# Causal masking of the layer-0 diagonal score blocks moved from PE accumulation to a GpSimd select on the probabilities

A Trainium2 kernel in raw Bass, reviewed for correctness before it was run.

## The reference

~~~python
import numpy as np
import jax
import jax.numpy as jnp
def _softmax(x, axis=-1):
    return jax.nn.softmax(x, axis=axis)
def _gelu(x):
    return jax.nn.gelu(x, approximate=True)
def _silu(x):
    return jax.nn.silu(x)
def _sigmoid(x):
    return jax.nn.sigmoid(x)
def _layernorm(x, axis=-1, eps=1e-05):
    m = jnp.mean(x, axis=axis, keepdims=True)
    v = jnp.var(x, axis=axis, keepdims=True)
    return (x - m) / jnp.sqrt(v + eps)
def _scatter_add(tgt, idx, src, axis=0):
    return tgt.at[idx].add(src)
def _segment_sum(src, seg, n):
    return jax.ops.segment_sum(src, seg, n)
kernel_name = 'mk_adaln_d2_jaxref_r8_84080a'
def setup_inputs(seed: int=0):
    np.random.seed(seed)
    _w = jnp.asarray
    def _L0_attn_setup():
        import jax, jax.numpy as jnp
        import numpy as np
        D_MODEL = 256
        NUM_HEADS = 16
        HEAD_DIM = D_MODEL // NUM_HEADS
        SCALE = HEAD_DIM ** (-0.5)
        ALPHA = 1.0
        key = jax.random.key(seed)
        ks = jax.random.split(key, 9)
        B, T = (2, 256)
        s = 0.02
        w = lambda k: jax.random.normal(k, (D_MODEL, D_MODEL), jnp.float32) * s
        b = lambda k: jax.random.normal(k, (D_MODEL,), jnp.float32) * s
        return {'x': jax.random.normal(ks[0], (B, T, D_MODEL), jnp.float32), 'q_w': w(ks[1]), 'q_b': b(ks[2]), 'k_w': w(ks[3]), 'k_b': b(ks[4]), 'v_w': w(ks[5]), 'v_b': b(ks[6]), 'o_w': w(ks[7]), 'o_b': b(ks[8])}
    _L0_attn_in = _L0_attn_setup()
    def _L0_ffn_setup():
        import jax, jax.numpy as jnp
        import numpy as np
        HIDDEN = 256
        INTER = 704
        B, S = (2, 256)
        def _ternary(key, shape):
            return jax.random.randint(key, shape, -1, 2).astype(jnp.float32)
        key = jax.random.key(seed)
        ks = jax.random.split(key, 7)
        x = jax.random.normal(ks[0], (B, S, HIDDEN), dtype=jnp.float32)
        gate_w = _ternary(ks[1], (INTER, HIDDEN))
        up_w = _ternary(ks[2], (INTER, HIDDEN))
        down_w = _ternary(ks[3], (HIDDEN, INTER))
        gate_s = jax.random.uniform(ks[4], (INTER,), minval=0.01, maxval=0.1, dtype=jnp.float32)
        up_s = jax.random.uniform(ks[5], (INTER,), minval=0.01, maxval=0.1, dtype=jnp.float32)
        down_s = jax.random.uniform(ks[6], (HIDDEN,), minval=0.01, maxval=0.1, dtype=jnp.float32)
        return {'x': x, 'gate_w': gate_w, 'up_w': up_w, 'down_w': down_w, 'gate_s': gate_s, 'up_s': up_s, 'down_s': down_s}
    _L0_ffn_in = _L0_ffn_setup()
    _L0_c = _w((lambda *s: np.random.randn(*s).astype(np.float32) * 0.05)(1, 256))
    _L0_wmod = _w((lambda *s: np.random.randn(*s).astype(np.float32) * 0.05)(256, 6 * 256) * 256 ** (-0.5))
    def _L1_attn_setup():
        import jax, jax.numpy as jnp
        import numpy as np
        EMBED_DIM = 256
        NUM_HEADS = 16
        HEAD_DIM = EMBED_DIM // NUM_HEADS
        SCALE = EMBED_DIM ** (-0.5)
        key = jax.random.key(seed)
        ks = jax.random.split(key, 9)
        d = EMBED_DIM
        s = 1.0 / np.sqrt(d)
        inp = {'x': jax.random.normal(ks[0], (2, 256, d), dtype=jnp.float32), 'wq': jax.random.uniform(ks[1], (d, d), jnp.float32, -s, s), 'bq': jnp.zeros((d,), jnp.float32), 'wk': jax.random.uniform(ks[2], (d, d), jnp.float32, -s, s), 'bk': jnp.zeros((d,), jnp.float32), 'wv': jax.random.uniform(ks[3], (d, d), jnp.float32, -s, s), 'bv': jnp.zeros((d,), jnp.float32), 'wo': jax.random.uniform(ks[4], (d, d), jnp.float32, -s, s), 'bo': jnp.zeros((d,), jnp.float32)}
        return inp
    _L1_attn_in = _L1_attn_setup()
    def _L1_ffn_setup():
        import jax, jax.numpy as jnp
        import numpy as np
        HIDDEN = 256
        N_EXPERTS = 8
        N_SHARED = 2
        TOP_K = 2
        MOE_FF = 176
        SHARED_FF = N_SHARED * MOE_FF
        SCALE = 2.5
        BATCH, SEQ = (2, 128)
        key = jax.random.key(seed)
        ks = jax.random.split(key, 8)
        s = 0.02
        return {'hidden_states': jax.random.normal(ks[0], (BATCH, SEQ, HIDDEN), jnp.float32), 'gate_w': jax.random.normal(ks[1], (N_EXPERTS, HIDDEN), jnp.float32) * s, 'shared_wg': jax.random.normal(ks[2], (SHARED_FF, HIDDEN), jnp.float32) * s, 'shared_wu': jax.random.normal(ks[3], (SHARED_FF, HIDDEN), jnp.float32) * s, 'shared_wd': jax.random.normal(ks[4], (HIDDEN, SHARED_FF), jnp.float32) * s, 'exp_wg': jax.random.normal(ks[5], (N_EXPERTS, MOE_FF, HIDDEN), jnp.float32) * s, 'exp_wu': jax.random.normal(ks[6], (N_EXPERTS, MOE_FF, HIDDEN), jnp.float32) * s, 'exp_wd': jax.random.normal(ks[7], (N_EXPERTS, HIDDEN, MOE_FF), jnp.float32) * s}
    _L1_ffn_in = _L1_ffn_setup()
    _L1_c = _w((lambda *s: np.random.randn(*s).astype(np.float32) * 0.05)(1, 256))
    _L1_wmod = _w((lambda *s: np.random.randn(*s).astype(np.float32) * 0.05)(256, 6 * 256) * 256 ** (-0.5))
    _d = {'L0_attn_x': _L0_attn_in['x'], 'L0_attn_q_w': _L0_attn_in['q_w'], 'L0_attn_q_b': _L0_attn_in['q_b'], 'L0_attn_k_w': _L0_attn_in['k_w'], 'L0_attn_k_b': _L0_attn_in['k_b'], 'L0_attn_v_w': _L0_attn_in['v_w'], 'L0_attn_v_b': _L0_attn_in['v_b'], 'L0_attn_o_w': _L0_attn_in['o_w'], 'L0_attn_o_b': _L0_attn_in['o_b'], 'L0_ffn_gate_w': _L0_ffn_in['gate_w'], 'L0_ffn_up_w': _L0_ffn_in['up_w'], 'L0_ffn_down_w': _L0_ffn_in['down_w'], 'L0_ffn_gate_s': _L0_ffn_in['gate_s'], 'L0_ffn_up_s': _L0_ffn_in['up_s'], 'L0_ffn_down_s': _L0_ffn_in['down_s'], 'L0_c': _L0_c, 'L0_wmod': _L0_wmod, 'L1_attn_wq': _L1_attn_in['wq'], 'L1_attn_bq': _L1_attn_in['bq'], 'L1_attn_wk': _L1_attn_in['wk'], 'L1_attn_bk': _L1_attn_in['bk'], 'L1_attn_wv': _L1_attn_in['wv'], 'L1_attn_bv': _L1_attn_in['bv'], 'L1_attn_wo': _L1_attn_in['wo'], 'L1_attn_bo': _L1_attn_in['bo'], 'L1_ffn_gate_w': _L1_ffn_in['gate_w'], 'L1_ffn_shared_wg': _L1_ffn_in['shared_wg'], 'L1_ffn_shared_wu': _L1_ffn_in['shared_wu'], 'L1_ffn_shared_wd': _L1_ffn_in['shared_wd'], 'L1_ffn_exp_wg': _L1_ffn_in['exp_wg'], 'L1_ffn_exp_wu': _L1_ffn_in['exp_wu'], 'L1_ffn_exp_wd': _L1_ffn_in['exp_wd'], 'L1_c': _L1_c, 'L1_wmod': _L1_wmod}
    _x0 = _d['L0_attn_x']
    _d['L0_attn_x'] = jax.random.normal(jax.random.fold_in(jax.random.key(seed), 1), (1, 2048, 256), dtype=_x0.dtype)
    del _x0
    return _d
def reference(L0_attn_x, L0_attn_q_w, L0_attn_q_b, L0_attn_k_w, L0_attn_k_b, L0_attn_v_w, L0_attn_v_b, L0_attn_o_w, L0_attn_o_b, L0_ffn_gate_w, L0_ffn_up_w, L0_ffn_down_w, L0_ffn_gate_s, L0_ffn_up_s, L0_ffn_down_s, L0_c, L0_wmod, L1_attn_wq, L1_attn_bq, L1_attn_wk, L1_attn_bk, L1_attn_wv, L1_attn_bv, L1_attn_wo, L1_attn_bo, L1_ffn_gate_w, L1_ffn_shared_wg, L1_ffn_shared_wu, L1_ffn_shared_wd, L1_ffn_exp_wg, L1_ffn_exp_wu, L1_ffn_exp_wd, L1_c, L1_wmod):
    def _L0_attn_ref(x, q_w, q_b, k_w, k_b, v_w, v_b, o_w, o_b):
        import jax, jax.numpy as jnp
        import numpy as np
        D_MODEL = 256
        NUM_HEADS = 16
        HEAD_DIM = D_MODEL // NUM_HEADS
        SCALE = HEAD_DIM ** (-0.5)
        ALPHA = 1.0
        B, T, D = x.shape
        H, HD = (NUM_HEADS, HEAD_DIM)
        def proj_split(w, bias):
            y = x @ w.T + bias
            return y.reshape(B, T, H, HD).transpose(0, 2, 1, 3).reshape(B * H, T, HD)
        Q = proj_split(q_w, q_b)
        K = proj_split(k_w, k_b)
        V = proj_split(v_w, v_b)
        S = jnp.einsum('hid,hjd->hij', K, Q) * SCALE
        idx = jnp.arange(T)
        delta = idx[:, None] - idx[None, :]
        decay = jnp.where(delta < 0, 0.0, -delta.astype(jnp.float32) ** ALPHA)
        S = jnp.where(delta < 0, -jnp.inf, S) + decay
        C = jax.nn.softmax(S, axis=-1)
        attn = jnp.einsum('hij,hjd->hid', C, V)
        attn = attn.reshape(B, H, T, HD).transpose(0, 2, 1, 3).reshape(B, T, D)
        return attn @ o_w.T + o_b
    def _L0_ffn_ref(x, gate_w, up_w, down_w, gate_s, up_s, down_s):
        import jax, jax.numpy as jnp
        import numpy as np
        HIDDEN = 256
        INTER = 704
        B, S = (2, 256)
        def _ternary(key, shape):
            return jax.random.randint(key, shape, -1, 2).astype(jnp.float32)
        b, s, h = x.shape
        xf = x.reshape(b * s, h)
        g = jnp.einsum('th,ih->ti', xf, gate_w) * gate_s
        u = jnp.einsum('th,ih->ti', xf, up_w) * up_s
        hdn = jax.nn.silu(g) * u
        out = jnp.einsum('ti,hi->th', hdn, down_w) * down_s
        return out.reshape(b, s, -1)
    def _L1_attn_ref(x, wq, bq, wk, bk, wv, bv, wo, bo):
        import jax, jax.numpy as jnp
        import numpy as np
        EMBED_DIM = 256
        NUM_HEADS = 16
        HEAD_DIM = EMBED_DIM // NUM_HEADS
        SCALE = EMBED_DIM ** (-0.5)
        b, t, d = x.shape
        h, hd = (NUM_HEADS, HEAD_DIM)
        q = (x @ wq + bq).reshape(b, t, h, hd).transpose(0, 2, 1, 3)
        k = (x @ wk + bk).reshape(b, t, h, hd).transpose(0, 2, 1, 3)
        v = (x @ wv + bv).reshape(b, t, h, hd).transpose(0, 2, 1, 3)
        scores = jnp.einsum('bhqd,bhkd->bhqk', q, k) * SCALE
        probs = jax.nn.softmax(scores, axis=-1)
        attn = jnp.einsum('bhqk,bhkd->bhqd', probs, v)
        attn = attn.transpose(0, 2, 1, 3).reshape(b, t, d)
        return attn @ wo + bo
    def _L1_ffn_ref(hidden_states, gate_w, shared_wg, shared_wu, shared_wd, exp_wg, exp_wu, exp_wd):
        import jax, jax.numpy as jnp
        import numpy as np
        HIDDEN = 256
        N_EXPERTS = 8
        N_SHARED = 2
        TOP_K = 2
        MOE_FF = 176
        SHARED_FF = N_SHARED * MOE_FF
        SCALE = 2.5
        BATCH, SEQ = (2, 128)
        B, S, D = hidden_states.shape
        T = B * S
        xf = hidden_states.reshape(T, D)
        scores = jax.nn.sigmoid(xf @ gate_w.T)
        topk_w, topk_idx = jax.lax.top_k(scores, TOP_K)
        topk_w = topk_w / (topk_w.sum(axis=-1, keepdims=True) + 1e-20)
        topk_w = topk_w * SCALE
        shared_out = jax.nn.silu(xf @ shared_wg.T) * (xf @ shared_wu.T) @ shared_wd.T
        h = jax.nn.silu(jnp.einsum('td,efd->etf', xf, exp_wg)) * jnp.einsum('td,efd->etf', xf, exp_wu)
        all_out = jnp.einsum('etf,edf->etd', h, exp_wd)
        picked = all_out[topk_idx, jnp.arange(T)[:, None]]
        routed_out = (topk_w[..., None] * picked).sum(axis=1)
        return (shared_out + routed_out).reshape(B, S, D)
    x = L0_attn_x
    mod = (_silu(L0_c) @ L0_wmod).reshape(L0_c.shape[0], 6, 1, -1)
    sa, ca, ga, sb, cb, gb = (mod[:, 0], mod[:, 1], mod[:, 2], mod[:, 3], mod[:, 4], mod[:, 5])
    ga = (2 * (ga >= 0) - 1) * jnp.maximum(jnp.abs(ga), 0.25)
    gb = (2 * (gb >= 0) - 1) * jnp.maximum(jnp.abs(gb), 0.25)
    h = _layernorm(x, axis=-1) * (1 + ca) + sa
    x = x + ga * _L0_attn_ref(h, L0_attn_q_w, L0_attn_q_b, L0_attn_k_w, L0_attn_k_b, L0_attn_v_w, L0_attn_v_b, L0_attn_o_w, L0_attn_o_b)
    h = _layernorm(x, axis=-1) * (1 + cb) + sb
    x = x + gb * _L0_ffn_ref(h, L0_ffn_gate_w, L0_ffn_up_w, L0_ffn_down_w, L0_ffn_gate_s, L0_ffn_up_s, L0_ffn_down_s)
    mod = (_silu(L1_c) @ L1_wmod).reshape(L1_c.shape[0], 6, 1, -1)
    sa, ca, ga, sb, cb, gb = (mod[:, 0], mod[:, 1], mod[:, 2], mod[:, 3], mod[:, 4], mod[:, 5])
    ga = (2 * (ga >= 0) - 1) * jnp.maximum(jnp.abs(ga), 0.25)
    gb = (2 * (gb >= 0) - 1) * jnp.maximum(jnp.abs(gb), 0.25)
    h = _layernorm(x, axis=-1) * (1 + ca) + sa
    x = x + ga * _L1_attn_ref(h, L1_attn_wq, L1_attn_bq, L1_attn_wk, L1_attn_bk, L1_attn_wv, L1_attn_bv, L1_attn_wo, L1_attn_bo)
    h = _layernorm(x, axis=-1) * (1 + cb) + sb
    x = x + gb * _L1_ffn_ref(h, L1_ffn_gate_w, L1_ffn_shared_wg, L1_ffn_shared_wu, L1_ffn_shared_wd, L1_ffn_exp_wg, L1_ffn_exp_wu, L1_ffn_exp_wd)
    return x
_drawn_inputs = setup_inputs
def setup_inputs(seed=0):
    import zlib
    import numpy as np
    out = dict(_drawn_inputs(seed))
    spreads = {'L1_attn_bq': (0.0, 0.8),
     'L1_attn_bk': (0.0, 0.8),
     'L1_attn_bv': (0.0, 0.504),
     'L1_attn_bo': (0.0, 0.334)}
    factors = {'L0_attn_q_w': 8.0,
     'L0_attn_q_b': 8.0,
     'L0_attn_k_w': 8.0,
     'L0_attn_k_b': 8.0,
     'L0_attn_v_w': 3.22,
     'L0_attn_v_b': 8.0,
     'L0_attn_o_w': 3.212,
     'L0_attn_o_b': 8.0,
     'L1_attn_wq': 8.0,
     'L1_attn_wk': 8.0,
     'L1_attn_wv': 8.0,
     'L1_attn_wo': 3.795,
     'L1_ffn_gate_w': 8.0,
     'L1_ffn_shared_wg': 8.0,
     'L1_ffn_shared_wu': 8.0,
     'L1_ffn_shared_wd': 8.0,
     'L1_ffn_exp_wg': 8.0,
     'L1_ffn_exp_wu': 8.0,
     'L1_ffn_exp_wd': 8.0}
    for name, (base, spread) in spreads.items():
        noise = np.random.default_rng([zlib.crc32(name.encode()), seed]).standard_normal(out[name].shape)
        drawn = base * np.exp(spread * noise) if base else spread * noise
        out[name] = jnp.asarray(drawn.astype(out[name].dtype))
    for name, factor in factors.items():
        out[name] = (out[name] * factor).astype(out[name].dtype)
    return out
~~~

## The kernel before

This version passed the check below.

Parts that the change does not touch are left out, as marked.

~~~python
from contextlib import ExitStack
import numpy as np
import concourse.bass as bass
from concourse import mybir
F32 = mybir.dt.float32
F16 = mybir.dt.float16
BF16 = mybir.dt.bfloat16
ALU = mybir.AluOpType
ACT = mybir.ActivationFunctionType
AX = mybir.AxisListType
P = 128
T = 2048
D = 256
KD = D // P
NT = T // P
CH = 512
NCH = T // CH
TPC = CH // P
H = 16
HD = D // H
HG = 4
NG = H // HG
HP = HG // 2
NU = NCH * NG
GF = HG * HD
VW = HD + 1
ROW_PARTS = (0, 0, 1)
COL_PARTS = (0, 1, 0)
C0 = 2
M0 = C0 + HD * len(ROW_PARTS)
KM = M0
KS = M0 + 2
BIG = 2048.0
LEAD = 6
SCALES = (HD ** -0.5, D ** -0.5)
EPS = 1e-5
NE = 8
FE = 176
F0 = 704
F1 = NE * FE + 2 * FE
FS = (F0, F1)
NC = tuple(-(-f // P) for f in FS)
RC = NE * FE // P
NLAY = 2
CAUSAL = (True, False)
PRODUCTS = ((0, 0), (0, 1), (1, 0))
ROUTE = ((0, 3 * NT // 4), (3 * NT // 4, NT))
# ... lines 48 to 235 left out
IN_SLOT = ("mod", "ln", "qk", "v", "max", "mt", "ft", "bt", "op", "hg", "dn", "we", "lg", "rw")
SUM_BANK = 3
SLOT_BANK = (4, 6, 0, 2)
# ... lines 239 to 246 left out
def adaln_two_layers(nc, a):
    ctx = ExitStack()
    with ctx:
        def sb(name, shape, dt=F32):
            return ctx.enter_context(nc.sbuf_tensor(name, shape, dt))
        def sem(name):
            return ctx.enter_context(nc.semaphore(name))
        KW = H // 2 * T // 2
        x_sb = sb("x_sb", [P, NT, D])
        key_region = sb("key_region", [P, 2 * KW])
        v_region = sb("v_region", [P, NT * H * VW])
        row_region = sb("row_region", [P, 2 * NG * HP * CH // 2])
        probs = sb("probs", [P, 2, HG, CH])
        hT = sb("hT", [P, NCH, KD * CH])
        attn_region = sb("attn_region", [P, 2 * KD * CH])
        ffn_w = sb("ffn_w", [P, 2, KD * F1])
        w_row = sb("w_row", [P, KD, D])
        w_col = sb("w_col", [P, KD, D])
        w_v = sb("w_v", [P, KD, D])
        w_o = sb("w_o", [P, KD, D])
        b_row = sb("b_row", [P, KD])
        b_col = sb("b_col", [P, KD])
        b_v = sb("b_v", [P, D])
        b_o = sb("b_o", [P, D])
        out_sb = sb("out_sb", [P, CH])
        rden = sb("rden", [P, TPC, HG])
        mrow_t = sb("mrow_t", [P, CH], F16)
        mpart = sb("mpart", [P, NG, TPC * HG, NCH])
        mx = sb("mx", [P, TPC * HG])
        mp = sb("mp", [P, TPC * HG, 32], F16)
        ident = sb("ident", [P, P])
        identh = sb("identh", [P, P], F16)
        identb = sb("identb", [P, P], BF16)
        eye2 = sb("eye2", [P, 2, P], BF16)
        neg_m = sb("neg_m", [P, 2, P], BF16)
        neg_e = sb("neg_e", [P, 2, P], BF16)
        gab = sb("gab", [P, NLAY, 2 * D])
        modc = sb("modc", [P, NLAY, 8])
        stats = sb("stats", [P, TPC, 6])
        mv = sb("mv", [P, 2, TPC, 2])
        rstd = sb("rstd", [P, 2, TPC])
        vare = sb("vare", [P, TPC])
        half = sb("half", [P, TPC])
        c_sb = sb("c_sb", [P, 2 * KD])
        ce = sb("ce", [P, 2 * KD])
        cs = sb("cs", [P, 2 * KD])
        gate_s = sb("gate_s", [P, NC[0]])
        up_s = sb("up_s", [P, NC[0]])
        down_s = sb("down_s", [P, D])
        gate_w = sb("gate_w", [P, KD, NE])
        gate_w16 = sb("gate_w16", [P, 2, KD, NE], F16)
        tri = sb("tri", [P, NE, NE])
        esel = sb("esel", [3 * NE, RC, P], BF16)
        keys = key_region[:, 0:KW].bitcast(F16).rearrange("p (h t) -> p h t", h=H // 2)
        v_sb = v_region[:, :].rearrange("p (t h c) -> p t h c", t=NT, h=H)
        rows = row_region[:, 0:NG * HP * CH // 2].bitcast(F16).rearrange("p (g h t) -> p g h t", g=NG, h=HP)
        attn_n = attn_region[:, 0:TPC * D].rearrange("p (t d) -> p t d", t=TPC)
        attn_t = attn_region[:, TPC * D:].rearrange("p (k t) -> p k t", k=KD)
        xh = attn_region[:, :].rearrange("p (b t d) -> p b t d", b=2, t=TPC)
        WM = KD * 6 * D
        wmod = [key_region[:, KW + y * WM:KW + (y + 1) * WM].rearrange("p (k n) -> p k n", k=KD) for y in range(NLAY)]
        stage0 = KW + 2 * NC[0] * CH
        SW = KD * CH
        stage = [key_region[:, stage0 + b * SW:stage0 + (b + 1) * SW].bitcast(F16).rearrange("p (f k t) -> p f k t", f=KD, k=2)
                 for b in range(2)]
        hid = [[key_region[:, o + b * n * CH:o + (b + 1) * n * CH].bitcast(F16).rearrange("p (c k t) -> p c k t", c=n, k=2)
                for b in range(2)] for o, n in zip((KW, 0), NC)]
        hT32 = hT[:, :, :].rearrange("p q (k t) -> p q k t", k=KD)
# ... lines 315 to 349 left out
        psum = ctx.enter_context(nc.psum_tensor("psum", [P, 8, CH], F32))
        parts = nc.dram_tensor("parts", (2, 2, D, T), F16, kind="Internal").ap()
# ... lines 352 to 371 left out
        s_modc = sem("shifts_and_scales_ready")
        s_mod = sem("gates_ready")
        s_wo = sem("output_weights_scaled")
        s_wd = sem("down_weights_scaled")
        s_xb = sem("output_bias_added")
        s_mv = sem("ln_stats_ready")
        s_rstd = sem("ln_rstd_ready")
        s_xh = sem("normed_ready")
        s_fill = [sem(f"slot_filled{b}") for b in range(4)]
        s_free = [sem(f"slot_drained{b}") for b in range(4)]
        s_h = sem("high_part_ready")
        s_part = [sem(f"parts_stored{b}") for b in range(2)]
        s_key = [sem(f"keys_loaded{q}") for q in range(NCH)]
        s_row = [sem(f"rows_loaded{g}") for g in range(NG)]
        s_mp = sem("max_parts_ready")
        s_mrow = sem("max_rows_placed")
        s_e = sem("scores_ready")
        s_p = sem("probs_ready")
        s_pv = sem("probs_used")
        s_oc = sem("attn_copied")
        s_g = sem("gate_product")
        s_sil = sem("silu_ready")
        s_rp = sem("router_parts_ready")
        s_out = sem("output_stored")
        plan = stages()
        walk = [item for stage in plan for item in stage]
        slot, nth, seen = {}, {}, {}
        turn, count = {}, [0] * len(SLOT_BANK)
        first_of, last_before = {}, {}
        for n, items in enumerate(plan):
            used = set()
            for item in items:
                if item[0] in IN_SLOT:
                    family = slot_family(n, item)
                    turn[family] = turn.get(family, -1) + 1
                    b = family[turn[family] % len(family)]
                    count[b] += 1
                    own = ("hid", *item[1:]) if item[0] == "hg" else item
                    slot[own] = (b, count[b])
                    if b not in used:
                        first_of[own] = n
                    used.add(b)
            last_before[n + 1] = tuple(count)
        for item in walk:
            seen[item[0]] = seen.get(item[0], 0) + 1
            nth[item] = seen[item[0]]
        def filled(*item):
            return s_fill[slot[item][0]], slot[item][1]
        def drained(*item):
            return s_free[slot[item][0]], slot[item][1]
        def bank_of(item):
            return SLOT_BANK[slot[item][0]]
        def bank(b):
            return psum[:, b, :]
        def both(b):
            return psum[:, b:b + 2, :].rearrange("p a n -> p (a n)")
        def rows_loaded(y, n):
            i = n // NG
            return 128 * (i + 1) if y == 0 else 128 * NCH + 128 + 96 * i
        def xh_buf(q, tc):
            return 1 if q % 2 else tc % 2
        def split_of(q, tc):
            return s_low, [it for it in walk if it[0] == "ln" and it[1]].index(("ln", q, tc)) + 1
        def routed_count(tc, c):
            return [it for it in walk if it[0] == "hid" and it[1] == 1 and it[3] < RC].index(("hid", 1, tc, c)) + 1
        def last_hid(tc):
            return [it for it in walk if it[0] == "hid" and it[1] == 0 and it[2] == tc][-1]
        block = ctx.enter_context(nc.Block())
        @block.sync
        def _(sp):
            def load_attn():
                for dst, name in ((w_row, "w_row"), (w_col, "w_col"), (w_v, "w_v")):
                    sp.dma_start(dst[:, :, :], a[f"{name}0"].rearrange("(k p) n -> p k n", p=P)).then_inc(s_wattn, 16)
                load_output(0)
            def load_output(y):
# ... lines 447 to 451 left out
            def load_second_projections():
                for dst, name in zip(raw_attn, ("w_row1", "w_col1", "w_v1")):
                    sp.dma_start(dst, a[name].rearrange("(k p) n -> p k n", p=P)).then_inc(s_wraw, 16)
            def load_ffn(y):
                for i, name in enumerate(("w_gate", "w_up")):
# ... lines 457 to 467 left out
            def load_rows(y, n):
                i, g = n // NG, n % NG
                if n >= NG:
                    sp.wait_ge(s_e, HG * (S0[y] + first_step(y, n - NG + 1)))
                for par in range(2):
                    if y == 0 or i == 0:
                        sp.dma_start(rows[64 * par:64 * par + C0, g, :, :],
                                     a[f"row_const{y}"][:, :, i * CH:(i + 1) * CH]).then_inc(s_row[g], 16)
                    for k, part in enumerate(ROW_PARTS):
                        src = parts[0, part, g * GF:(g + 1) * GF, i * CH:(i + 1) * CH].rearrange(
                            "(h r c) t -> r c h t", r=2, c=HD)[par]
                        lo = 64 * par + C0 + HD * k
                        sp.dma_start(rows[lo:lo + HD, g, :, :], src).then_inc(s_row[g], 16)
            def load_keys(y, q):
                for b in range(2):
                    sp.wait_ge(s_part[b], 16 * nth["qk", y, q, 1])
                if y and q == 0:
                    sp.wait_ge(s_e, HG * S0[1])
                tok = slice(q * CH, (q + 1) * CH)
                for par in range(2):
                    for k, part in enumerate(COL_PARTS):
                        src = parts[1, part, :, tok].rearrange("(h r c) t -> r c h t", r=2, c=HD)[par]
                        lo = 64 * par + C0 + HD * k
                        sp.dma_start(keys[lo:lo + HD, :, tok], src).then_inc(s_key[q], 16)
            def place_maximum(y, n):
                sp.wait_ge(*drained("mt", y, n))
                for h in range(HG):
                    lo = 64 * (h % 2) + M0
                    sp.dma_start(rows[lo:lo + 2, n % NG, h // 2, :], mrow_t[32 * h:32 * h + 2, :]).then_inc(s_mrow, 16)
            def load_x(tc):
                sp.dma_start(x_sb[:, tc * TPC:(tc + 1) * TPC, :],
                             a["x"][tc * CH:(tc + 1) * CH, :].rearrange("(t p) d -> p t d", p=P)).then_inc(s_x[tc], 16)
            def load_wmod(y):
                sp.dma_start(wmod[y], a[f"wmod{y}"].rearrange("(k p) n -> p k n", p=P)).then_inc(s_wmod[y], 16)
            sp.dma_start(c_sb[:, :], a["c"]).then_inc(s_c, 16)
            load_x(0)
            sp.dma_start(ident[:, :], a["ident"]).then_inc(s_ident, 16)
            load_wmod(0)
            load_x(1)
            load_attn()
            load_x(2)
            load_x(3)
            for par in range(2):
                sp.dma_start(keys[64 * par:64 * par + C0, :, :], a["col_far"]).then_inc(s_kc, 16)
                sp.dma_start(keys[64 * par + M0:64 * par + KS, :, :], a["col_max"]).then_inc(s_kc, 16)
            load_wmod(1)
            for dst, name in ((identh, "identh"), (identb, "identb"), (gate_s, "gate_s"), (up_s, "up_s")):
                sp.dma_start(dst[:, :], a[name]).then_inc(s_const, 16)
            for dst, name in ((eye2, "eye2"), (neg_m, "neg_m"), (neg_e, "neg_e"), (esel, "esel")):
                sp.dma_start(dst[:, :, :], a[name]).then_inc(s_const, 16)
            sp.dma_start(down_s[:, :], a["down_s"].partition_broadcast(P)).then_inc(s_const, 16)
            sp.dma_start(gate_w[:, :, :], a["gate_w"].rearrange("(k p) n -> p k n", p=P)).then_inc(s_const, 16)
            sp.dma_start(tri[:, :, :], a["tri"].partition_broadcast(P)).then_inc(s_const, 16)
            for it in walk:
                if it[0] == "qk":
                    store_parts(*it[1:])
                elif it[0] == "keys":
                    load_keys(*it[1:])
                elif it[0] == "rows":
                    load_rows(*it[1:])
                elif it[0] == "place":
                    place_maximum(*it[1:])
                elif it == ("load", 0):
                    load_down(0)
                    sp.wait_ge(*filled("mod", 1))
                    load_second_projections()
                    load_ffn(0)
# ... lines 535 to 542 left out
                elif it == ("load", 3):
                    sp.wait_ge(s_pv, S0[2])
                    load_down(1)
                elif it[0] == "dn" and it[1] == 1:
                    sp.wait_ge(*drained(*it))
                    for t in range(TPC * it[2] + 2 * it[3], TPC * it[2] + 2 * it[3] + 2):
# ... lines 549 to 551 left out
        def _(pool):
            chain = [0]
            def link(ins):
                chain[0] += 1
                ins.then_inc(s_pool, 1)
                pool.wait_ge(s_pool, chain[0])
            def reciprocal_root(q, tc):
                j = nth["st", q, tc] - 1
                pool.wait_ge(s_mv, j + 1)
                if j:
                    pool.wait_ge(s_rstd, j)
                link(nc.gpsimd.tensor_scalar(vare[:, :], mv[:, j % 2, :, 1], EPS, None, ALU.add))
                if j >= 2:
                    pool.wait_ge(s_xh, j - 1)
                nc.gpsimd.tensor_tensor(rstd[:, j % 2, :], vare[:, :], half[:, :], ALU.pow).then_inc(s_rstd, 1)
            def scale_wo(y):
                pool.wait_ge(s_mod, y + 1)
                pool.wait_ge(s_wattn, (128, 208)[y])
                for g in range(KD):
                    link(nc.gpsimd.tensor_tensor(w_o[:, g, :], w_o[:, g, :], gab[:, y, 0:D], ALU.mult))
                nc.gpsimd.tensor_tensor(b_o[:, :], b_o[:, :], gab[:, y, 0:D], ALU.mult).then_inc(s_wo, 1)
                pool.wait_ge(s_wo, y + 1)
            def add_bias(y, tc):
                pool.wait_ge(s_xh, nth["nm", 2 * y, tc])
                for t in range(TPC * tc, TPC * tc + TPC):
                    ins = nc.gpsimd.tensor_tensor(x_sb[:, t, :], x_sb[:, t, :], b_o[:, :], ALU.add)
                ins.then_inc(s_xb, 1)
            def split_projections():
                pool.wait_ge(s_wraw, 48)
                pool.wait_ge(*filled("v", 0, NCH - 1))
                for raw, w in zip(raw_attn, w16):
                    link(nc.gpsimd.tensor_copy(w[:, 0, :, :], raw))
                    ins = nc.gpsimd.tensor_tensor(w[:, 1, :, :], raw, w[:, 0, :, :], ALU.subtract)
                ins.then_inc(s_w16, 1)
            def split_ffn(y):
                pool.wait_ge(s_wffn[y], 32)
                if y:
                    pool.wait_ge(*filled("hid", 0, NCH - 1, NC[0] - 1))
                else:
                    pool.wait_ge(s_const, 16 * 11)
                    link(nc.gpsimd.tensor_copy(gate_w16[:, 0, :, :], gate_w[:, :, :]))
                    link(nc.gpsimd.tensor_tensor(gate_w16[:, 1, :, :], gate_w[:, :, :], gate_w16[:, 0, :, :], ALU.subtract))
                for d in range(KD):
                    for i in range(2):
                        link(nc.gpsimd.tensor_copy(up_gate[y][i][:, 0, d, :], raw_up_gate[y][i][:, d, :]))
                        ins = nc.gpsimd.tensor_tensor(up_gate[y][i][:, 1, d, :], raw_up_gate[y][i][:, d, :],
                                                      up_gate[y][i][:, 0, d, :], ALU.subtract)
                ins.then_inc(s_f16, 1)
            def split_down(y):
                pool.wait_ge(s_wdown[y], 32)
                if y == 0:
                    for b in range(2):
                        pool.wait_ge(s_part[b], 16 * nth["qk", 0, NCH - 1, 1])
                    link(nc.gpsimd.tensor_tensor(gab[:, y, D:2 * D], gab[:, y, D:2 * D], down_s[:, :], ALU.mult))
                for c in range(NC[y]):
                    f = fsize(y, c)
                    link(nc.gpsimd.tensor_tensor(down_t[0:f, c % 2, :], raw_down[y][0:f, c, :], gab[0:f, y, D:2 * D], ALU.mult))
                    link(nc.gpsimd.tensor_copy(down[y][c][0:f, 0, :], down_t[0:f, c % 2, :]))
                    ins = nc.gpsimd.tensor_tensor(down[y][c][0:f, 1, :], down_t[0:f, c % 2, :], down[y][c][0:f, 0, :], ALU.subtract)
                    if c < NC[y] - 1:
                        link(ins)
                ins.then_inc(s_wd, 1)
            def low_features(item):
                q, tc = item[1:]
                pool.wait_ge(*drained(*item))
                for c in range(KD):
                    ins = nc.gpsimd.tensor_tensor(hT16[tc][:, 1, c, :], mod_t[xh_buf(q, tc)][:, c, :], hT16[tc][:, 0, c, :], ALU.subtract)
                ins.then_inc(s_low, 1)
            def low_hidden(item):
                y, tc, c = item[1:]
                k, f = nth[item], fsize(y, c)
                pool.wait_ge(s_hi, k)
                nc.gpsimd.tensor_tensor(hid[y][tc % 2][0:f, c, 1, :], utmp[k % 2][0:f, :], hid[y][tc % 2][0:f, c, 0, :],
                                        ALU.subtract).then_inc(s_lo, 1)
            link(nc.gpsimd.memset(half[:, :], -0.5))
            for it in walk:
                if it[0] == "st":
                    reciprocal_root(*it[1:])
                elif it[0] == "wo":
                    scale_wo(it[1])
                elif it[0] == "xb":
                    add_bias(*it[1:])
                elif it[0] == "wp":
                    split_projections()
                elif it[0] == "wf":
                    split_ffn(it[1])
                elif it[0] == "wd":
                    split_down(it[1])
                elif it[0] == "ln" and it[1]:
                    low_features(it)
                elif it[0] == "hh" and it[1] == 0:
                    low_hidden(it)
        @block.tensor
        def _(pe):
            def open_slot(item):
                b, k = slot[item]
                if k >= 2:
                    pe.wait_ge(s_free[b], k - 1)
                if b >= 2 and first_of.get(item, 0) >= 2:
                    y = first_of[item] // 2 - 1
                    pe.wait_ge(s_p, HG * S0[y + 1])
                    pe.wait_ge(s_oc, NU * (y + 1))
                return bank_of(item)
            def modulation(item):
                y = item[1]
                b = open_slot(item)
                pe.wait_ge(s_cs, 1)
                pe.wait_ge(s_wmod[y], 16)
                for i, col in enumerate((2, 5)):
                    for k in range(KD):
                        pe.matmul(bank(b)[:, i * D:(i + 1) * D], csb[:, y * KD + k, :],
                                  wmod[y][:, k, col * D:(col + 1) * D], start=(k == 0), stop=(k == KD - 1))
                for i in range(8):
                    col = (0, 1, 3, 4)[i // 2] * D + (i % 2) * P
                    for k in range(KD):
                        mm = pe.matmul(bank(b + 1)[:, i:i + 1], wmod[y][:, k, col:col + P],
                                       cs[:, y * KD + k:y * KD + k + 1], start=(k == 0), stop=(k == KD - 1))
                mm.then_inc(filled(*item)[0], 1)
# ... lines 670 to 718 left out
            def max_pair(item):
                y, n, hp, r, q = item[1:]
                i, g = n // NG, n % NG
                b = open_slot(item)
                pe.wait_ge(s_row[g], rows_loaded(y, n))
                pe.wait_ge(s_key[q], 96 * (y + 1))
                pe.wait_ge(s_kc, 64)
                last = CAUSAL[y] and q == i
                w = (r + 1) * P if last else CH
                for par in range(2):
                    at = slice(64 * par, 64 * par + KM)
                    mm = pe.matmul(bank(b + par)[:, 0:w], rows[at, g, hp, r * P:(r + 1) * P],
                                   keys[at, g * HP + hp, q * CH:q * CH + w], start=True, stop=not last)
                if last:
                    for z in range(2):
                        for par in range(2):
                            at = slice(64 * par, 64 * par + 64)
                            mm = pe.matmul(bank(b + par)[:, w - P:w], eye2[at, z, :], neg_m[at, z, :], start=False, stop=(z == 1))
                mm.then_inc(filled(*item)[0], 1)
            def max_transpose(item):
                b = open_slot(item)
                pe.wait_ge(s_mp, nth["mp", item[1], item[2]])
                for r in range(TPC):
                    mm = pe.matmul(bank(b)[:, r * P:(r + 1) * P], mp[:, r * HG:(r + 1) * HG, :].rearrange("p h c -> p (h c)"),
                                   identh[:, :], start=True, stop=True)
                mm.then_inc(filled(*item)[0], 1)
            def scores(y, s, n, jt, hp):
                i, g = n // NG, n % NG
                if jt == 0 and hp == 0:
                    pe.wait_ge(s_mrow, 64 * (y * NU + n + 1))
                if s == 0 and hp == 0:
                    for b in (2, 3):
                        pe.wait_ge(s_free[b], last_before[2 * y + 1][b])
                off = max(0, jt - TPC * i) * P if CAUSAL[y] else 0
                diag = CAUSAL[y] and jt >= TPC * i
                e = HG * (S0[y] + s) + 2 * hp
                for par in range(2):
                    if e + par >= 3:
                        pe.wait_ge(s_p, e + par - 2)
                    at = slice(64 * par, 64 * par + KS)
                    mm = pe.matmul(bank((e + par) % 3)[:, off:CH], keys[at, g * HP + hp, jt * P:(jt + 1) * P],
                                   rows[at, g, hp, off:CH], start=True, stop=not diag)
                    if not diag:
                        mm.then_inc(s_e, 1)
                if diag:
                    for z in range(2):
                        for par in range(2):
                            at = slice(64 * par, 64 * par + 64)
                            mm = pe.matmul(bank((e + par) % 3)[:, off:off + P], eye2[at, z, :], neg_e[at, z, :],
                                           start=False, stop=(z == 1))
                            if z == 1:
                                mm.then_inc(s_e, 1)
            def values(y, s, n, jt, z):
                i, g = n // NG, n % NG
                off = max(0, jt - TPC * i) * P if CAUSAL[y] else 0
                lo, hi = (max(off, z * CH // 2), (z + 1) * CH // 2) if jt else (0, CH * (1 - z))
                if z == 0:
                    pe.wait_ge(s_p, HG * (S0[y] + s + 1))
                if jt == 0 and z == 0:
                    pe.wait_ge(*drained("v", y, (NCH - 1) if not CAUSAL[y] else i))
                    if y * NU + n:
                        pe.wait_ge(s_oc, y * NU + n)
                if lo < hi:
                    for h in range(HG):
                        mm = pe.matmul(psum[32 * h:32 * h + VW, SUM_BANK, lo:hi], v_sb[:, jt, g * HG + h, :],
                                       probs[:, (S0[y] + s) % 2, h, lo:hi], start=(jt == 0),
                                       stop=(z == 1 and jt == steps_of(y, n) - 1))
                    if z == 1 or jt == 0:
                        mm.then_inc(s_pv, 1)
            def sums_transpose(item):
                b = open_slot(item)
                pe.wait_ge(s_oc, nth["oc", item[1], item[2]])
                for t in range(TPC):
                    mm = pe.transpose(bank(b)[:, t * P:(t + 1) * P], out_sb[:, t * P:(t + 1) * P], ident[:, :])
                mm.then_inc(filled(*item)[0], 1)
            def back_transpose(item):
                y, i = item[1:]
                b = open_slot(item)
                pe.wait_ge(*drained("ft", y, NG * i + NG - 1))
                for f in range(KD):
                    for t in range(TPC):
                        mm = pe.transpose(bank(b + f)[:, t * P:(t + 1) * P], attn_n[:, t, f * P:(f + 1) * P], ident[:, :])
                mm.then_inc(filled(*item)[0], 1)
            def output(item):
# ... lines 803 to 837 left out
            def down_product(item):
                y, tc, z = item[1:]
                b = open_slot(item)
                pe.wait_ge(s_wd, y + 1)
                pe.wait_ge(s_lo, max(nth[it] for it in walk if it[0:3] == ("hh", y, tc)))
                for r in range(2):
                    tok = slice((2 * z + r) * P, (2 * z + r + 1) * P)
# ... lines 845 to 870 left out
            for it in walk:
# ... lines 872 to 879 left out
                elif it[0] == "max":
                    if it[1:3] == (0, 0) and it[3:] == (0, 0, 0):
                        pe.wait_ge(s_const, 16 * 11)
                    max_pair(it)
                elif it[0] == "mt":
# ... lines 885 to 908 left out
        def _(act):
# ... lines 910 to 932 left out
            def high_parts(item):
# ... lines 934 to 938 left out
                for f in range(KD):
                    nc.scalar.activation(stage[(k - 1) % 2][:, f, 0, :], bank(bank_of(item) + f), ACT.Identity,
                                         bias=(b_row, b_col)[side][:, f:f + 1]).then_inc(s_h, 1)
            def exps(y, s, n, jt, hp):
                i = n // NG
                off = max(0, jt - TPC * i) * P if CAUSAL[y] else 0
                if s == 0 and y == 0 and hp == 0:
                    act.wait_ge(s_mod, NLAY)
                if S0[y] + s >= 2 and hp == 0:
                    act.wait_ge(s_pv, S0[y] + s - 1)
                for par in range(2):
                    e = HG * (S0[y] + s) + 2 * hp + par
                    act.wait_ge(s_e, e + 1)
                    nc.scalar.activation(probs[:, (S0[y] + s) % 2, 2 * hp + par, off:CH], psum[:, e % 3, off:CH],
                                         ACT.Exp, scale=SCALES[y]).then_inc(s_p, 1)
            def copy_maximum(item):
                act.wait_ge(*filled(*item))
                if nth[item] > 1:
                    act.wait_ge(s_mrow, 64 * (nth[item] - 1))
                nc.scalar.activation(mrow_t[:, :], bank(bank_of(item)), ACT.Identity).then_inc(drained(*item)[0], 1)
            def copy_out(item):
                y, n = item[1:]
                act.wait_ge(s_pv, S0[y] + first_step(y, n + 1))
                if nth[item] > 1:
                    u = nth[item] - 2
                    act.wait_ge(*filled("ft", u // NU, u % NU))
                nc.scalar.activation(out_sb[:, :], bank(SUM_BANK), ACT.Identity).then_inc(s_oc, 1)
            def copy_features(item):
                y, i = item[1:]
# ... lines 968 to 976 left out
            def silu(item):
# ... lines 978 to 980 left out
                if k > 2:
                    act.wait_ge(*drained(*[it for it in walk if it[0] == "hid"][k - 3]))
                nc.scalar.activation(sil[k % 2][0:f, :], psum[0:f, bank_of(("hid", y, tc, c)), :], ACT.Silu,
                                     scale=gate_s[0:f, c:c + 1] if y == 0 else 1.0).then_inc(s_sil, 1)
            def high_hidden(item):
                y, tc, c = item[1:]
# ... lines 987 to 1030 left out
        def _(dve):
# ... lines 1032 to 1036 left out
            V = nc.vector
# ... lines 1038 to 1048 left out
            def shifts(item):
                y, b = item[1], bank_of(item)
                dve.wait_ge(*filled(*item))
                link(V.tensor_copy(gab[:, y, :], bank(b)))
                V.tensor_copy(modc[:, y, :], bank(b + 1)[:, 0:8]).then_inc(drained(*item)[0], 1)
                dve.wait_ge(*drained(*item))
                for i in (2, 6):
# ... lines 1056 to 1112 left out
            def normalise(item):
                y, n = item[1:]
                g, b = n % NG, bank_of(item)
                if g == 0 and n:
                    dve.wait_ge(*filled("bt", y, n // NG - 1))
                elif g == 0 and y:
                    dve.wait_ge(*split_of(2, NCH - 2))
# ... lines 1120 to 1134 left out
            def add_ffn(item):
                y, tc, z = item[1:]
                dve.wait_ge(*filled(*item))
                tiles = x_sb[:, TPC * tc + 2 * z:TPC * tc + 2 * z + 2, :].rearrange("p t d -> p (t d)")
                V.tensor_tensor(tiles, bank(bank_of(item)), tiles, ALU.add).then_inc(drained(*item)[0], 1)
            def reduce_pair(item):
                y, n, hp, r, q = item[1:]
# ... lines 1142 to 1145 left out
                at = r * HG + 2 * hp
                V.tensor_reduce(mpart[:, n % NG, at:at + 2, q:q + 1], psum[:, b:b + 2, 0:w], AX.X, ALU.max).then_inc(
                    drained(*item)[0], 1)
            def max_parts(item):
# ... lines 1150 to 1208 left out
            def router_rows(item):
                tc = item[1]
                dve.wait_ge(*filled(*item))
                V.tensor_copy(wT[0:3 * NE, tc * CH:(tc + 1) * CH], psum[0:3 * NE, bank_of(item), :]).then_inc(drained(*item)[0], 1)
            for it in walk:
                if it[0] == "cv":
# ... lines 1215 to 1237 left out
                elif it[0] == "hid":
                    hidden(it)
                elif it[0] == "hh" and it[1] == 1:
                    low_hidden(it)
                elif it[0] == "rt":
# ... lines 1243 to 1245 left out
def constants():
    bf = np.dtype("bfloat16")
    t = np.arange(T)
    i = np.arange(P)
    far = int(round(1 / SCALES[0]))
    col_far = np.ones((C0, H // 2, T), np.float16)
    col_far[0] = far * t
    col_max = np.ones((2, H // 2, T), np.float16)
    col_max[0] = BIG
    row0 = np.ones((C0, HP, T), np.float16)
    row0[1] = -far * t
    lower = np.where(i[None, :] > i[:, None], -1e30, 0)
    def halves(m):
        m = m.reshape(2, P // 2, P).transpose(1, 0, 2)
        return np.concatenate([m, m]).astype(bf)
    e = np.arange(NE)
    esel = np.zeros((3 * NE, RC, P), np.float32)
    for f in range(NE * FE):
        esel[f // FE::NE, f // P, f % P] = 1
    return {
        "ident": np.eye(P, dtype=np.float32), "identb": np.eye(P).astype(bf), "identh": np.eye(P, dtype=np.float16),
        "eye2": halves(np.eye(P)), "neg_m": halves(lower), "neg_e": halves(lower.T),
        "col_far": col_far, "col_max": col_max, "row_const0": row0, "row_const1": np.zeros((C0, HP, T), np.float16),
        "tri": (e[None, :] < e[:, None]).astype(np.float32), "esel": esel.astype(bf),
    }
def laid_out(v):
    v = {k: np.asarray(x) for k, x in v.items()}
    def columns(b):
        n = -(-b.shape[0] // P)
        out = np.zeros((n * P,), b.dtype)
        out[:b.shape[0]] = b
        return np.ascontiguousarray(out.reshape(n, P).T)
    c = np.concatenate([v["L0_c"].reshape(KD, P), v["L1_c"].reshape(KD, P)]).T
    a = {
        "x": v["L0_attn_x"].reshape(T, D), "c": c, "wmod0": v["L0_wmod"], "wmod1": v["L1_wmod"],
        "w_row0": v["L0_attn_k_w"].T, "w_col0": v["L0_attn_q_w"].T, "w_v0": v["L0_attn_v_w"].T,
        "b_row0": columns(v["L0_attn_k_b"]), "b_col0": columns(v["L0_attn_q_b"]),
        "b_v0": v["L0_attn_v_b"], "b_o0": v["L0_attn_o_b"], "w_o0": v["L0_attn_o_w"].T,
        "w_row1": v["L1_attn_wq"], "w_col1": v["L1_attn_wk"], "w_v1": v["L1_attn_wv"],
        "b_row1": columns(v["L1_attn_bq"]), "b_col1": columns(v["L1_attn_bk"]),
        "b_v1": v["L1_attn_bv"], "b_o1": v["L1_attn_bo"], "w_o1": v["L1_attn_wo"],
        "w_gate0": v["L0_ffn_gate_w"].T, "w_up0": v["L0_ffn_up_w"].T, "w_down0": v["L0_ffn_down_w"].T,
        "gate_s": columns(v["L0_ffn_gate_s"]), "up_s": columns(v["L0_ffn_up_s"]), "down_s": v["L0_ffn_down_s"],
        "w_gate1": np.concatenate([v["L1_ffn_exp_wg"].reshape(NE * FE, D), v["L1_ffn_shared_wg"]]).T,
        "w_up1": np.concatenate([v["L1_ffn_exp_wu"].reshape(NE * FE, D), v["L1_ffn_shared_wu"]]).T,
        "w_down1": np.concatenate([v["L1_ffn_exp_wd"].transpose(0, 2, 1).reshape(NE * FE, D), v["L1_ffn_shared_wd"].T]),
        "gate_w": v["L1_ffn_gate_w"].T,
    }
    return {k: np.ascontiguousarray(x) for k, x in {**a, **constants()}.items()}
def kernel(**inputs):
    import concourse.bacc as bacc
# ... lines 1297 to 1299 left out
    aps = {k: nc.dram_tensor(f"in_{k}", x.shape, mybir.dt.from_np(x.dtype), kind="ExternalInput").ap()
           for k, x in arrays.items()}
    aps["out"] = nc.dram_tensor("out", (T, D), F32, kind="ExternalOutput").ap()
# ... lines 1303 to 1306 left out
~~~

## The change

In the causal layer, each diagonal 128x128 block of scores was masked by extra bf16 matmuls that accumulated -1e30 on top of the scores in PSUM. This version drops those matmuls, so each score bank is written by one `start=True, stop=True` matmul. ScalarE exponentiates the unmasked block, and GpSimd then sets the future keys to zero in place in `probs` with `affine_select`. A new semaphore, `s_seen`, tells PE when a masked pair of heads may enter the value product.

~~~diff
--- before.py
+++ after.py
@@ -278,9 +278,9 @@
         identh = sb("identh", [P, P], F16)
         identb = sb("identb", [P, P], BF16)
         eye2 = sb("eye2", [P, 2, P], BF16)
         neg_m = sb("neg_m", [P, 2, P], BF16)
-        neg_e = sb("neg_e", [P, 2, P], BF16)
+        past = sb("past", [P, P])
         gab = sb("gab", [P, NLAY, 2 * D])
         modc = sb("modc", [P, NLAY, 8])
         stats = sb("stats", [P, TPC, 6])
         mv = sb("mv", [P, 2, TPC, 2])
@@ -386,8 +386,9 @@
         s_mp = sem("max_parts_ready")
         s_mrow = sem("max_rows_placed")
         s_e = sem("scores_ready")
         s_p = sem("probs_ready")
+        s_seen = sem("future_keys_cleared")
         s_pv = sem("probs_used")
         s_oc = sem("attn_copied")
         s_g = sem("gate_product")
         s_sil = sem("silu_ready")
@@ -424,8 +425,12 @@
         def bank(b):
             return psum[:, b, :]
         def both(b):
             return psum[:, b:b + 2, :].rearrange("p a n -> p (a n)")
+        def diagonal(y, n, jt):
+            return CAUSAL[y] and jt >= TPC * (n // NG)
+        def masked_pairs(*one):
+            return [it[1:] for it in walk if it[0] == "sc" and diagonal(it[1], it[3], it[4])].index(one) + 1
         def rows_loaded(y, n):
             i = n // NG
             return 128 * (i + 1) if y == 0 else 128 * NCH + 128 + 96 * i
         def xh_buf(q, tc):
@@ -510,11 +515,11 @@
             for par in range(2):
                 sp.dma_start(keys[64 * par:64 * par + C0, :, :], a["col_far"]).then_inc(s_kc, 16)
                 sp.dma_start(keys[64 * par + M0:64 * par + KS, :, :], a["col_max"]).then_inc(s_kc, 16)
             load_wmod(1)
-            for dst, name in ((identh, "identh"), (identb, "identb"), (gate_s, "gate_s"), (up_s, "up_s")):
+            for dst, name in ((identh, "identh"), (identb, "identb"), (past, "past"), (gate_s, "gate_s"), (up_s, "up_s")):
                 sp.dma_start(dst[:, :], a[name]).then_inc(s_const, 16)
-            for dst, name in ((eye2, "eye2"), (neg_m, "neg_m"), (neg_e, "neg_e"), (esel, "esel")):
+            for dst, name in ((eye2, "eye2"), (neg_m, "neg_m"), (esel, "esel")):
                 sp.dma_start(dst[:, :, :], a[name]).then_inc(s_const, 16)
             sp.dma_start(down_s[:, :], a["down_s"].partition_broadcast(P)).then_inc(s_const, 16)
             sp.dma_start(gate_w[:, :, :], a["gate_w"].rearrange("(k p) n -> p k n", p=P)).then_inc(s_const, 16)
             sp.dma_start(tri[:, :, :], a["tri"].partition_broadcast(P)).then_inc(s_const, 16)
@@ -610,8 +615,15 @@
                     ins = nc.gpsimd.tensor_tensor(down[y][c][0:f, 1, :], down_t[0:f, c % 2, :], down[y][c][0:f, 0, :], ALU.subtract)
                     if c < NC[y] - 1:
                         link(ins)
                 ins.then_inc(s_wd, 1)
+            def clear_future(y, s, n, jt, hp):
+                off = (jt - TPC * (n // NG)) * P
+                pool.wait_ge(s_p, HG * (S0[y] + s) + 2 * hp + 2)
+                if s == 0 and hp == 0:
+                    pool.wait_ge(s_const, 16 * 11)
+                block = probs[:, (S0[y] + s) % 2, 2 * hp:2 * hp + 2, off:off + P]
+                nc.gpsimd.affine_select(block, block, [[0, 2], [1, P]], ALU.is_ge, 0.0, base=0, channel_multiplier=-1).then_inc(s_seen, 1)
             def low_features(item):
                 q, tc = item[1:]
                 pool.wait_ge(*drained(*item))
                 for c in range(KD):
@@ -636,8 +648,10 @@
                 elif it[0] == "wf":
                     split_ffn(it[1])
                 elif it[0] == "wd":
                     split_down(it[1])
+                elif it[0] == "sc" and diagonal(it[1], it[3], it[4]):
+                    clear_future(*it[1:])
                 elif it[0] == "ln" and it[1]:
                     low_features(it)
                 elif it[0] == "hh" and it[1] == 0:
                     low_hidden(it)
@@ -749,32 +763,24 @@
                 if s == 0 and hp == 0:
                     for b in (2, 3):
                         pe.wait_ge(s_free[b], last_before[2 * y + 1][b])
                 off = max(0, jt - TPC * i) * P if CAUSAL[y] else 0
-                diag = CAUSAL[y] and jt >= TPC * i
                 e = HG * (S0[y] + s) + 2 * hp
                 for par in range(2):
                     if e + par >= 3:
                         pe.wait_ge(s_p, e + par - 2)
                     at = slice(64 * par, 64 * par + KS)
                     mm = pe.matmul(bank((e + par) % 3)[:, off:CH], keys[at, g * HP + hp, jt * P:(jt + 1) * P],
-                                   rows[at, g, hp, off:CH], start=True, stop=not diag)
-                    if not diag:
-                        mm.then_inc(s_e, 1)
-                if diag:
-                    for z in range(2):
-                        for par in range(2):
-                            at = slice(64 * par, 64 * par + 64)
-                            mm = pe.matmul(bank((e + par) % 3)[:, off:off + P], eye2[at, z, :], neg_e[at, z, :],
-                                           start=False, stop=(z == 1))
-                            if z == 1:
-                                mm.then_inc(s_e, 1)
+                                   rows[at, g, hp, off:CH], start=True, stop=True)
+                    mm.then_inc(s_e, 1)
             def values(y, s, n, jt, z):
                 i, g = n // NG, n % NG
                 off = max(0, jt - TPC * i) * P if CAUSAL[y] else 0
                 lo, hi = (max(off, z * CH // 2), (z + 1) * CH // 2) if jt else (0, CH * (1 - z))
                 if z == 0:
                     pe.wait_ge(s_p, HG * (S0[y] + s + 1))
+                    if diagonal(y, n, jt):
+                        pe.wait_ge(s_seen, masked_pairs(y, s, n, jt, HP - 1))
                 if jt == 0 and z == 0:
                     pe.wait_ge(*drained("v", y, (NCH - 1) if not CAUSAL[y] else i))
                     if y * NU + n:
                         pe.wait_ge(s_oc, y * NU + n)
@@ -1263,9 +1269,9 @@
     for f in range(NE * FE):
         esel[f // FE::NE, f // P, f % P] = 1
     return {
         "ident": np.eye(P, dtype=np.float32), "identb": np.eye(P).astype(bf), "identh": np.eye(P, dtype=np.float16),
-        "eye2": halves(np.eye(P)), "neg_m": halves(lower), "neg_e": halves(lower.T),
+        "eye2": halves(np.eye(P)), "neg_m": halves(lower), "past": np.where(i[None, :] >= i[:, None], 3e38, 0).astype(np.float32),
         "col_far": col_far, "col_max": col_max, "row_const0": row0, "row_const1": np.zeros((C0, HP, T), np.float16),
         "tri": (e[None, :] < e[:, None]).astype(np.float32), "esel": esel.astype(bf),
     }
 def laid_out(v):
~~~

## The check

The check is the build for the chip, then a run in the instruction-level simulator with its race detector on. The run must end, and the outputs must be finite and agree with the reference within bounds. The ways it can end:

A. it passes
B. a data race: two accesses to the same memory (SBUF, PSUM or DRAM) that nothing orders, a PSUM bank conflict among them
C. a semaphore race: a wait that different increments can meet, or an increment or clear that is not ordered with a wait and can change what the wait sees
D. deadlock or hang: instructions wait on each other for ever, whether the build finds the cycle, the simulator stops, or the run times out
E. NaN or inf turns up in an output or on the way
F. wrong values: finite, but they differ from the reference by more than the check allows
G. a read of memory that was never written or still holds another tile's data, or an access out of bounds
H. the build refuses the kernel: no space, an operand or instruction that the hardware rules do not allow, or a check of the builder such as low-precision accumulation
I. the chip stops the program with an error

## The review, before the run

**Numerics of the unmasked exponent (least trusted).** The old path added `neg_e` before `ACT.Exp`, so future keys gave exp(-huge) = 0. ScalarE now exponentiates them raw.
- `col_far[0] = far * t` and `row0[1] = -far * t`, with far = 4 and scale 0.25, contribute j - i to the exponent. This is the decay for j <= i, but it is positive growth for j > i. It reaches +127 inside a diagonal block.
- The subtracted maximum covers only allowed keys, because `max_pair` still applies `neg_m`. It does not bound the future keys.
- Content size: q and k have standard deviation about 16 * 0.16 = 2.56. The scaled dot product over 16 channels therefore has about 6.5.
- At the first query and last key of a block, the exponent is about 127 plus content minus a maximum of roughly 0 to 10, so typically 110 to 127. FP32 exp overflows above 88.7.
- About 30*31/2, or some 450, elements per head and block lie beyond distance 98. With 16 heads and 16 blocks, on the order of 100,000 infinities are written into `probs`.
- They appear from the first unit onwards. For token 0 against key 127, the content would have to fall by 38, about four standard deviations of the difference, to avoid overflow.

The select should remove them before PE reads, since a true select has no inf*0. The final output could then be right. However, ACT writes inf and `affine_select` reads it, so a simulator that demands finite intermediates stops there. The unused `past` constant, with 3e38 where no clamp is wanted, does nothing to bound the exponent.

**Mask geometry.** Partitions are keys and columns are queries. Pattern `[[0, 2], [1, P]]` with `channel_multiplier=-1` keeps column - partition >= 0. `off = (jt - TPC * (n // NG)) * P` matches the scores. Columns after the block are all past keys. Safe.

**probs ordering.**
- ACT writes, and Pool waits `s_p >= HG*(S0+s)+2*hp+2`, which is exactly both exps of that pair.
- PE waits `s_seen` at z == 0, even when that half has no columns (off >= 256), so z == 1 is covered by program order.
- ACT reuses the buffer only after `s_pv`, which follows PE's `s_seen` wait. The in-place Pool write is therefore ordered on both sides.

**s_seen counts.** There are 16 causal units * 4 diagonal steps * 2 pairs = 128 increments, all from Pool in walk order. `masked_pairs(..., HP - 1)` returns the one-based index of the second pair. Layer 1 is excluded by `CAUSAL`.

**s_e and PSUM.** Each pair still gives two increments. Bank reuse still waits `s_p` at `e + par - 2`. With `stop=True` there is no open group left behind.

**Constants.** The DMA count is 5 + 3 + 3 = 11, so every `16 * 11` wait still holds. `past` takes 512 bytes per partition, the same as `neg_e`. It is loaded and never read, which is harmless.

**Deadlock.** Pool is now on the attention critical path. Its "sc" work waits on ACT work for the same item and, at `s == 0 and hp == 0`, also on the constant loads (`s_const`). A cycle needs an earlier Pool item to wait on something later in the walk. The candidates are `split_projections` on `filled("v", 0, NCH - 1)` and `split_down(0)` on the last `qk` stores. `stages()` is not shown, so this cannot be closed fully. The shared walk order makes it unlikely.

**Build.** The operands are SBUF FP32 with a [128, 2, 128] view, so Pool touches no PSUM. The local name `block` shadows the outer one only inside the function. Argument order is a small risk.

The overflow is certain on these inputs. The remaining question is whether the check tolerates an inf that is later replaced. The previous version kept its masks finite at -1e30 throughout.

Chances: A 29%, B 3%, C 1%, D 8%, E 50%, F 3%, G 1%, H 4%, I 1%.

Forecast: E.

## The result

The version produced NaN or inf.

~~~text
NonfiniteError: dt.float32@psum_set:[[4096, 128], [1, 512]]_acted has 218 nonfinite elements, 0.3326416015625%
~~~

## Why

The fault is that the mask moved from before the exponential to after it. In `scores`, the old diagonal branch added `neg_e[at, z, :]`, built from `lower` with -1e30, into the score bank before ScalarE read it. The change removes that branch and closes each bank with `start=True, stop=True`. `exps` is unchanged, so `ACT.Exp` now receives raw scores for keys that lie in the query's future.

Those raw scores are not bounded. The distance term comes from `col_far[0] = far * t` and `row0[1] = -far * t`, with `far` = round(1 / 0.25) = 4. It adds 4(j - i) to the score of key j for query i. After `scale=SCALES[y]`, which is 0.25 in layer 0, it adds j - i to the exponent.

For past keys this is the decay. For future keys in a diagonal block it grows to +127. The subtracted maximum does not cover them, because `max_pair` still masks with `neg_m` and so sees allowed keys only. fp32 exp overflows above about 88.7.

The message fits this place. The pattern `[[4096, 128], [1, 512]]` is 128 partitions at a step of 8 × 512 elements, so it is one whole PSUM bank. Among the exponents that means one with `off` = 0, which includes the first diagonal step of each query chunk, `jt == TPC * i`. The figure 218 / 65536 is 0.3326416015625%.

A distance d occurs 128 - d times in the block, so an overflow at every distance of k or more gives n(n + 1)/2 elements with n = 128 - k. For n = 20 that is 210 and for n = 21 it is 231. The count therefore lies between sharp cutoffs at distances 108 and 107, which corresponds to content about 19 below the query's maximum. Content varies from element to element, so this is an equivalent and not an exact border.

`clear_future` waits on `s_p`, which `exps` increments. It can only replace values that have already been produced, and the message speaks of the activation's own result.

No repair is shown. The smallest one the evidence supports, not run as an edit, is to return the diagonal masking to `scores`:
- restore the `neg_e` tile, its load and its constant;
- restore `diag`, `stop=not diag`, the `if not diag:` guard on the first `s_e` increment (without it a diagonal pair would count twice) and the two-pass `eye2` and `neg_e` branch;
- drop `clear_future`, its dispatch, `s_seen` and the wait in `values`.

With `past` removed as well, that is the previous version, which passed, apart from unused helpers. It cures the cause, since masked scores reach the exponential as large negative numbers. `past` should go at the same time. With `neg_e` back and `past` kept there would be 12 loads on `s_const`, and the `16 * 11` waits would no longer cover all of them.

Using `past` as a minimum after the exponential would not help, because the infinity would already have been written. The select pattern, the `s_seen` counts and the unread `past` load have nothing to do with this failure.

The message does not name the instruction, unit or head. It also leaves open whether the select, the Pool ordering and the final values would have been right, and whether Pool's new place in the walk could deadlock.

## On a chip

Possibly only the checker objects: the code puts `clear_future` and the `s_seen` wait between the exponential and the value product, so if `affine_select` truly replaces the infinities, PE never reads them. Nothing shown settles how `affine_select` treats an infinite input, or what the chip's exp returns for a finite input this large, so harm on a chip is neither shown nor excluded.

## The review in hindsight

The review was right, and the deciding step was to follow the distance term past the diagonal: "This is the decay for j <= i, but it is positive growth for j > i. It reaches +127 inside a diagonal block." Together with the note that `max_pair` still masks with `neg_m`, this showed that nothing bounded the exponent, and the review placed the infinity at ScalarE's write.

One estimate was loose. It gave "some 450" overflowing elements per head and block from a cutoff at distance 98, while the one bank reported has 218. One bank does not test the average, but the total of "on the order of 100,000" rests on the same guess of a maximum between 0 and 10.

The 29% left on a pass reflected the doubt whether an infinity that is later overwritten is tolerated. The code could not answer that, but the check as printed does: ending E is a NaN or inf "in an output or on the way". The run agreed.

## What to carry to other kernels

When a mask moves from before an exponential to after it, work out the largest exponent the masked positions can now reach, with every additive term in it. A decay that is harmless on the allowed side can grow on the forbidden side. A maximum taken over allowed positions gives no bound for the others. The run above stopped on non-finite elements in the activation's result, so a later select that would overwrite them does not save the check.
